# A change to a kernel

A Trainium2 kernel in raw Bass. Each change is traced through the code before it is run; then its result is given, and at the end why.

## The inputs

From the reference program:

~~~python
kernel_name = 'mk_metaformer_d2_conv_nchw256_r4_a02302'
~~~

The reference program's inputs, by name, type and shape:

~~~text
x: float32 [16, 64, 16, 16]
L0_conv_ca_w1: float32 [4, 64]
L0_conv_ca_b1: float32 [4]
L0_conv_ca_w2: float32 [64, 4]
L0_conv_ca_b2: float32 [64]
L0_conv_sa_w: float32 [1, 64, 3, 3]
L0_conv_sa_b: float32 [1]
L0_conv_tp_w1: float32 [4, 64]
L0_conv_tp_b1: float32 [4]
L0_conv_tp_w2: float32 [1, 4]
L0_conv_tp_b2: float32 [1]
L0_ffn_router_w: float32 [8, 64]
L0_ffn_w1: float32 [8, 64, 64]
L0_ffn_b1: float32 [8, 64]
L0_ffn_w2: float32 [8, 64, 64]
L0_ffn_b2: float32 [8, 64]
L1_conv_Wq: float32 [128, 64]
L1_conv_bq: float32 [128]
L1_conv_Wk: float32 [16, 64]
L1_conv_bk: float32 [16]
L1_conv_Wv: float32 [16, 64]
L1_conv_bv: float32 [16]
L1_conv_Wo: float32 [64, 128]
L1_conv_bo: float32 [64]
L1_ffn_Wr: float32 [64, 8]
L1_ffn_br: float32 [8]
L1_ffn_W1: float32 [8, 64, 64]
L1_ffn_b1: float32 [8, 64]
L1_ffn_g1: float32 [8, 64]
L1_ffn_be1: float32 [8, 64]
L1_ffn_m1: float32 [8, 64]
L1_ffn_v1: float32 [8, 64]
L1_ffn_W2: float32 [8, 64, 64]
L1_ffn_b2: float32 [8, 64]
L1_ffn_g2: float32 [8, 64]
L1_ffn_be2: float32 [8, 64]
L1_ffn_m2: float32 [8, 64]
L1_ffn_v2: float32 [8, 64]
L1_ffn_Wo: float32 [8, 64, 64]
L1_ffn_bo: float32 [8, 64]
~~~

## The kernel

This version passes the check below. Parts that the changes do not touch are left out, as marked.

~~~python
from contextlib import ExitStack
import numpy as np
import concourse.bass as bass
from concourse import mybir
F32 = mybir.dt.float32
F32R = mybir.dt.float32r
F16 = mybir.dt.float16
BF16 = mybir.dt.bfloat16
ALU = mybir.AluOpType
ACT = mybir.ActivationFunctionType
AX_X = mybir.AxisListType.X
P = 128
C = 64
B, H, W = 16, 16, 16
N = H * W
HALVES = 2
BH = B // HALVES
COLS = BH * N
Q = 512
NQ = COLS // Q
# ... lines 21 to 23 left out
E = 8
PAIRS = E // 2
HEADS, KD = 8, 16
# ... lines 27 to 30 left out
STEP = 256.0
SCALE = STEP * 2 ** 20
TOP = STEP * 2 ** 23
QUANT = 0.85
POS = np.float32(QUANT) * np.float32(C * N - 1)
LOW = int(np.floor(POS))
W_HIGH = float(np.float32(POS - np.floor(POS)))
W_LOW = float(np.float32(1) - np.float32(W_HIGH))
RANK = C * N - LOW
# ... lines 40 to 47 stand in the diff
H1_TILES = 8
ACT_COLS = 1024
DVE_COLS = COLS - ACT_COLS
def weight_columns():
    return [
        ("center", P), ("mean", P), ("eps", 4), ("tap_th", 40), ("tp_b1", 1), ("tp_w2", P), ("tp_b2", 1),
        ("sa_b", 1), ("tap_sum", P), ("ca_w1", 8), ("ca_b1", 1), ("ca_w2", P), ("ca_b2", 1),
        ("mask8", 8), ("gt_sel", 8), ("ones", 1), ("half_sel", P), ("ident", P), ("group", P),
        ("router", E), ("sel", HALVES * PAIRS * P), ("b2", P), ("w1", PAIRS * P),
        ("b1", PAIRS), ("expert_rank", E), ("w2", PAIRS * C),
# ... lines 58 to 69 left out
def metaformer_kernel(nc, x_dram, weights_dram, out_dram):
    ctx = ExitStack()
    with ctx:
        def sb(name, shape, dt=F32):
            return ctx.enter_context(nc.sbuf_tensor(name, shape, dt))
        def sem(name):
            return ctx.enter_context(nc.semaphore(name))
        WT = sb("weights", [P, NCOL])
        def w(name, rows=slice(0, P), cols=None):
            a, b = AT[name]
            if cols is not None:
                a, b = a + cols.start, a + cols.stop
            return WT[rows, a:b]
        X = sb("x_resid", [P, COLS])
        HID = sb("hidden_of_all_tokens", [P, BH * COLS])
        QX, QT, SW, REL, AB, SQ, XC, RS = (HID[:, i * COLS:(i + 1) * COLS] for i in range(BH))
        T = sb("x_normed", [P, COLS])
        PADDED = sb("taps_padded", [18, FLAT + 2 * LEAD])
        SHIFTED = sb("taps_shifted", [18, FLAT])
        TH = sb("threshold_hidden", [40, COLS])
        U = sb("gated_x", [P, COLS])
        pooled = sb("pooled", [P, BH])
        ca_h = sb("channel_hidden", [8, BH])
        CW = sb("channel_weights", [P, BH])
        thr = sb("threshold", [P, 1])
        thr_half = sb("threshold_less_half_step", [P, 1])
        thr_top = sb("threshold_above", [P, 1])
        step = sb("bit_step", [P, 1])
# ... lines 98 to 108 stand in the diff
        picked1 = sb("kept_picked_max", [P, 2])
        spread2 = sb("picked_spread", [P, 2, GROUP])
        both = sb("order_statistics", [P, 2])
        fail = sb("failed", [P, 1])
        fail_int = sb("failed_any", [1, 1], mybir.dt.int32)
        above = sb("above_max", [P, 1])
        above8 = sb("above_max_spread", [P, 8])
# ... lines 116 to 120 left out
        SEL = sb("share_select", [P, PAIRS * P], BF16)
# ... lines 122 to 125 left out
        TILES = B * N // P
# ... lines 127 to 139 left out
        CT = sb("combine_rows", [P, COLS], BF16)
        G, HS, H2 = (t[:, :].rearrange("p (g q) -> p g q", g=PAIRS) for t in (QT, U, QX))
        EKV = REL[0:4 * KD, :]
        EKVT = AB[:, 0:1024]
        MB = AB[:, 1024:2048].rearrange("p (h b c) -> p h b c", h=HALVES, b=BH)
        BD = H2.rearrange("p g (b n) -> p (g b) n", n=P)
        Q0 = G[:, 0:2]
        QB = HS
        QS = G[:, 2:4]
# ... lines 149 to 169 left out
        fT = sb("f_weights_rows", [E, N])
        FW = SW.rearrange("p (e n) -> p e n", e=E)
        FB = REL[:, 0:N]
        H1 = HID[:, 0:H1_TILES * Q].rearrange("p (t q) -> p t q", q=Q)
        HW = HS
        PS = ctx.enter_context(nc.psum_tensor("ps", [P, 8, Q], F32))
        w_in, w2_in, late_in = sem("weights_in"), sem("weights2_in"), sem("late_weights_in")
        x_in = [sem(f"x_in{q}") for q in range(NQ)]
        xc_ready, xc_copied, sq_ready, var_ready = sem("xc_ready"), sem("xc_copied"), sem("sq_ready"), sem("var_ready")
        ln_taken, rs_ready, t_ready = sem("ln_taken"), sem("rs_ready"), sem("t_ready")
# ... lines 180 to 185 stand in the diff
        u_ready, comp_ready = sem("u_ready"), sem("complement_ready")
        thr_ready, dve_counted, act_counted, counted = sem("thr_ready"), sem("dve_counted"), sem("act_counted"), sem("counted")
        chain_v, chain_g = sem("vector_chain"), sem("gpsimd_chain")
        tail_ready, top_counted, tail_spread = sem("tail_ready"), sem("top_counted"), sem("tail_spread")
        gt_ready, gt_spread = sem("gt_ready"), sem("gt_spread")
        parts_chain, parts_ready = sem("parts_chain"), sem("parts_ready")
        logits_ready, lead_ready, tanh_ready, combine_ready = sem("logits_ready"), sem("lead_ready"), sem("tanh_ready"), sem("combine_ready")
        ct_ready, ct_out, x_added = sem("ct_ready"), sem("ct_out"), sem("x_added")
        z_ready, gelu_done, cb_ready = sem("z_ready"), sem("gelu_done"), sem("cb_ready")
        hs_ready, w2_done = sem("hs_ready"), sem("w2_done")
        y_taken, top_used = sem("y_taken"), sem("top_used")
        kv_ready, kmax_ready, kb_chain, ek_exp, ek_ready = (sem(n) for n in ("kv_ready", "kmax_ready", "kb_chain", "ek_exp", "ek_ready"))
        krec_ready, v_out, ekt_ready, ekt_out = (sem(n) for n in ("krec_ready", "v_out", "ekt_ready", "ekt_out"))
        q_ready, q_biased, qb_ready, qmax_ready, qsub_ready = (sem(n) for n in ("q_ready", "q_biased", "qb_ready", "qmax_ready", "qsub_ready"))
        qexp_ready, qsum_ready, qrec_ready, qn_ready, qs_ready = (sem(n) for n in ("qexp_ready", "qsum_ready", "qrec_ready", "qn_ready", "qs_ready"))
        cx_ready, cx_out, heads_ready, bd_ready, mb_ready, mb_out = (sem(n) for n in ("cx_ready", "cx_out", "heads_ready", "bd_ready", "mb_ready", "mb_out"))
        a_ready, x3_ready = sem("a_ready"), sem("x3_ready")
        bn_chain, bn_rs, fl_ready, fl_chain, fe_ready, fw_ready = (sem(n) for n in ("bn_chain", "bn_rs", "fl_ready", "fl_chain", "fe_ready", "fw_ready"))
        ft_ready, ft_out, fb_ready, fb_out, bias_added = (sem(n) for n in ("ft_ready", "ft_out", "fb_ready", "fb_out", "bias_added"))
        z1_ready, h1_ready, z2_ready = sem("z1_ready"), sem("h1_ready"), sem("z2_ready")
        hw_ready, wo_done = sem("hw_ready"), sem("wo_done")
        diag_ready, a2_ready, wo_in, parts_in, rows_zeroed = sem("diag_ready"), sem("a2_ready"), sem("wo_in"), sem("parts_in"), sem("rows_zeroed")
        c2_ready, c2_out = sem("c2_ready"), sem("c2_out")
        w2s_ready, fbias_ready, fbias_out = sem("w2s_ready"), sem("fbias_ready"), sem("fbias_out")
        low_ready, below_ready, pick_chain, pick_ready, pick_spread, branch_ready = (sem(n) for n in ("low_ready", "below_ready", "pick_chain", "pick_ready", "pick_spread", "branch_ready"))
        warm_ready = sem("warm_ready")
        x4_ready = sem("x4_ready")
        diff_ready, mask_ready, gated_ready, x1_ready = sem("diff_ready"), sem("mask_ready"), sem("gated_ready"), sem("x1_ready")
        out_done = sem("out_done")
        def cols(q, n=Q):
            return slice(q * n, (q + 1) * n)
# ... lines 217 to 220 left out
        class Chain:
            def __init__(self, eng, s):
                self.eng, self.s, self.n = eng, s, 0
            def __call__(self, ins):
                self.n += 1
                ins.then_inc(self.s, 1)
            def wait(self):
                self.eng.wait_ge(self.s, self.n)
# ... lines 229 to 271 left out
        LO, HI = slice(0, C), slice(C, P)
        def keep_clock(pe, ap, bank, n):
            for _ in range(n):
                pe.matmul(PS[:, bank, 0:N], ap[:, 0:P], ap[:, 0:N], start=True, stop=True)
        WARM = 6
        Z_BANK = (0, 5, 6, 1)
        CB_BANK = (2, 7, 4)
        Y_BANK = 3
# ... lines 280 to 287 left out
        def _(sp):
# ... lines 289 to 299 left out
            for h in range(HALVES):
                for k in range(PARTS):
                    at = C * h + E * k
# ... lines 303 to 305 left out
            for b in range(BH):
                if b % 2 == 0:
                    sp.wait_ge(abs_ready, b // 2 + 1)
                g = b * HALVES * GROUP
                sp.dma_start(QT[g:g + HALVES * GROUP, :].rearrange("j (c n) -> j c n", c=C // GROUP), AB[:, b * N:(b + 1) * N]).then_inc(q_in, 16)
# ... lines 311 to 317 left out
            for u in range(NQ):
                sp.wait_ge(x4_ready, 2 * u + 2)
                for h in range(HALVES):
                    sp.dma_start(o_v[h, :, 2 * u:2 * u + 2], X[h * C:(h + 1) * C, cols(u)].rearrange("c (b n) -> c b n", n=N)).then_inc(out_done, 16)
            sp.wait_ge(out_done, 16 * HALVES * NQ)
        @block.tensor
        def _(pe):
            pe.wait_ge(warm_ready, 1)
            keep_clock(pe, XC, 7, 3)
# ... lines 327 to 329 left out
            for q in range(NQ + 3):
# ... lines 331 to 334 left out
                if q == 3:
                    pe.wait_ge(w2_in, 16)
                if q >= 3:
                    pe.wait_ge(xc_copied, NQ)
                    pe.wait_ge(t_ready, q - 2)
                    pe.matmul(PS[0:40, 4 + q - 3], w("tap_th"), T[:, cols(q - 3)], start=True, stop=True).then_inc(taps_ready, 1)
# ... lines 341 to 356 stand in the diff
                pe.wait_ge(taps_out, q + 1)
                pe.matmul(maps(PS[:, 4 + q]), w("tap_sum", slice(0, 18)), padded_maps(SHIFTED, q),
                          start=True, stop=True).then_inc(sw_ready, 1)
            def sum_counts(r):
# ... lines 361 to 376 stand in the diff
            pe.matmul(PS[:, 1, 0:GROUP * KEPT + 2], w("group"), spread[:, :], start=True, stop=True).then_inc(pick_spread, 1)
            pe.wait_ge(pick_ready, 2)
            pe.matmul(PS[:, 2, 0:2 * GROUP], w("group"), spread2[:, :, :].rearrange("p s j -> p (s j)"), start=True, stop=True).then_inc(pick_spread, 1)
            pe.wait_ge(pick_ready, 3)
# ... lines 381 to 387 stand in the diff
                pe.matmul(PS[:, 1, 0:8], w("group"), above8[:, :], start=True, stop=True).then_inc(tail_spread, 1)
                pe.wait_ge(top_counted, 1)
                pe.wait_ge(thr_ready, SEARCH_BITS + 1)
                pe.matmul(PS[:, 0, 0:2], group16[:, :], counts[:, :], start=True, stop=True).then_inc(tail_spread, 1)
            pe.wait_ge(gt_ready, 1)
            pe.matmul(PS[:, 2, 0:BH], w("half_sel"), gt8[:, :], start=True, stop=True).then_inc(gt_spread, 1)
            pe.wait_ge(top_used, 1)
            pe.wait_ge(sw_out, NQ)
# ... lines 396 to 403 left out
            pe.wait_ge(late_in, 16)
            pe.wait_ge(sw_out, NQ)
            def route(q):
                pe.wait_ge(t_ready, NQ + q + 1)
                for j in range(4 * q, 4 * q + 4):
                    for h, rows in enumerate((LO, HI)):
                        last = pe.matmul(PS[:, (4, 7)[h], cols(j, E)], T[rows, cols(j, P)], w("router", rows), start=True, stop=True)
                last.then_inc(logits_ready, 1)
            def moe_up(s):
# ... lines 413 to 417 left out
                for h, rows in enumerate((LO, HI)):
                    z = tile_of(2 * s + h, Z_BANK)
                    for e, out in ((2 * p, LO), (2 * p + 1, HI)):
                        last = pe.matmul(z[out], pair("w1", e, C, rows), T[rows, cols(u)], start=True, stop=True)
                last.then_inc(z_ready, 1)
            def moe_share(s):
# ... lines 424 to 426 left out
                for h, rows in enumerate((LO, HI)):
# ... lines 428 to 430 left out
                    for e, out in enumerate((LO, HI)):
                        last = pe.matmul(cb[out], SEL[rows, cols(2 * p + e, C)], CT[rows, cols(u)], start=True, stop=True)
                    last.then_inc(cb_ready, 1)
            def moe_down(s):
# ... lines 435 to 442 left out
                for h, out in enumerate((LO, HI)):
                    last = pe.matmul(PS[out, Y_BANK], pair("w2", p, C), HID[:, cols(2 * s + h)], start=False, stop=p == PAIRS - 1)
# ... lines 445 to 457 left out
            for g in range(2):
                for j in range(8):
                    last = pe.transpose(PS[:, (2, 7)[g]].bitcast(BF16)[:, cols(j, P)], combine3[:, 16 * g + 2 * j:16 * g + 2 * j + 2].rearrange("p t s -> p (t s)"), ident16[:, :])
# ... lines 461 to 485 left out
            def queries(it):
                if it >= 2:
                    pe.wait_ge(q_biased, it - 1)
                for h in range(HALVES):
                    last = pe.matmul(PS[:, it % 2, cols(h, N)], w("wq", cols=cols(h, P)), T[:, cols(it, N)], start=True, stop=True)
# ... lines 491 to 494 left out
            for g in range(2):
                pe.wait_ge(ek_ready, 2 * g + 2)
                pe.wait_ge(v_out, 2 * g + 2)
                for t in range(8):
                    last = pe.transpose(PS[:, 4 + g, cols(t, 4 * KD)], EKV[:, cols(8 * g + t, P)], w("ident", slice(0, 4 * KD), slice(0, 4 * KD)))
                last.then_inc(ekt_ready, 1)
            pe.wait_ge(ln_taken, 3 * NQ)
            for it in range(BH):
                if it % 4 == 0:
                    pe.wait_ge(ekt_out, it // 4 + 1)
                for jj in range(2):
                    tile = (2 * it + jj) * 4 * KD
                    last = pe.matmul(PS[0:32, 2, cols(it, 32)], EKVT[:, tile + 32:tile + 64], EKVT[:, tile:tile + 32], start=jj == 0, stop=jj == 1)
            last.then_inc(cx_ready, 1)
            pe.wait_ge(cx_out, 1)
            for h in range(HALVES):
                last = pe.matmul(PS[:, 3, cols(h, P)], w("to_heads", slice(0, 32), cols(h, P)),
# ... lines 512 to 515 left out
            for h in range(HALVES):
                pe.wait_ge(bd_ready, h + 1)
                for b in range(BH):
                    last = pe.matmul(PS[:, 4 + h, cols(b, C)], BD[:, h * BH + b], w("wo"), start=True, stop=True)
# ... lines 520 to 522 left out
            for it in range(BH):
# ... lines 524 to 526 left out
                for h in range(HALVES):
                    last = pe.matmul(PS[h * C:(h + 1) * C, 6 + it % 2, 0:N], MB[:, h, it], QS[:, it % 2, cols(h, N)], start=True, stop=True)
# ... lines 529 to 531 left out
            def f_route(q):
                pe.wait_ge(t_ready, 3 * NQ + q + 1)
                for b in (2 * q, 2 * q + 1):
                    for jj in range(2):
                        last = pe.matmul(PS[:, 4, cols(jj, E)], T[:, b * N + jj * P:b * N + (jj + 1) * P], w("f_wr"),
                                         start=b == 0 and jj == 0, stop=b == BH - 1 and jj == 1, skip_group_check=True)
                return last
            for q in range(NQ + 3):
# ... lines 540 to 543 left out
                if q >= 3:
                    last = f_route(q - 3)
            last.then_inc(fl_ready, 1)
            def f_up(s):
                u, p = s // PAIRS, s % PAIRS
                for h, rows in enumerate((LO, HI)):
# ... lines 550 to 552 left out
                    for e, out in ((2 * p, LO), (2 * p + 1, HI)):
                        last = pe.matmul(z[out], pair("f_w1", e, C, rows), T[rows, cols(u)], start=True, stop=True)
# ... lines 555 to 567 left out
            def f_down(s):
# ... lines 569 to 573 left out
                first, final = p == 0, p == PAIRS - 1
# ... lines 575 to 579 left out
            def f_weights_2():
                pe.wait_ge(fw_ready, 1)
                for jj in range(2):
                    last = pe.transpose(PS[0:E, 5, cols(jj, P)], f_logits[:, jj], w("ident"))
# ... lines 584 to 598 left out
            for e in range(E):
                wo = (pair("f_wo", e // 2, C, LO), wo_other[LO, cols(e // 2, C)])[e % 2]
                last = pe.matmul(PS[0:E, 7, 0:P].rearrange("p (d c) -> p d c", d=HALVES), c2_rows[LO, e],
# ... lines 602 to 625 left out
        def _(act):
            x_v = x_dram.rearrange("(h b) c y x -> h c b (y x)", h=HALVES)
            for q in range(NQ):
                act.dma_start(X[C:P, cols(q)].rearrange("c (b n) -> c b n", n=N), x_v[1, :, 2 * q:2 * q + 2]).then_inc(x_in[q], 16)
            act.preload_act_table_set("natural_log_exp_and_others")
            act.wait_ge(w_in, 16)
            for q in range(NQ + 1):
                if q < NQ:
                    ln_act_rstd(act, 0, q, 0)
                if q >= 1:
                    act.wait_ge(t_ready, q)
                    act.activation(AB[:, cols(q - 1)], T[:, cols(q - 1)], ACT.Abs, scale=SCALE).then_inc(abs_ready, 1)
            act.preload_act_table(ACT.Sigmoid)
            act.wait_ge(w2_in, 16)
            act.wait_ge(zeroed, 1)
            for q in range(NQ):
                act.wait_ge(taps_ready, q + 1)
                act.activation(TH[32:40, cols(q)], PS[32:40, 4 + q], ACT.Relu, bias=w("tp_b1", slice(32, 40))).then_inc(th_out, 1)
# ... lines 644 to 660 stand in the diff
                act.wait_ge(thr_ready, r + 1)
# ... lines 662 to 682 stand in the diff
                    act.activation(SQ[:, :], QT[:, :], ACT.Sigmoid, bias=thr_top[:, 0:1], scale=-1.0,
                                   accum_out=counts[:, 1:2]).then_inc(top_counted, 1)
            for q in range(NQ):
                act.wait_ge(diff_ready, 2 * q + 2)
                act.activation(AB[:, cols(q)], AB[:, cols(q)], ACT.Sigmoid, scale=10.0 / SCALE).then_inc(mask_ready, 1)
            act.preload_act_table_set("natural_log_exp_and_others")
            act.wait_ge(below_ready, 1)
            act.wait_ge(late_in, 16)
            act.activation(bn_a[:, :], w("bn_v"), ACT.Ln, bias=w("eps", cols=slice(2, 3))).then_inc(bn_rs, 1)
            act.wait_ge(bn_rs, 1)
            act.activation(bn_a[:, :], bn_a[:, :], ACT.Exp, scale=-0.5).then_inc(bn_rs, 1)
            ln_act(act, 1, 1)
            act.preload_act_table(ACT.Gelu)
            def moe_gelu(s):
                p = s % PAIRS
                act.wait_ge(z_ready, s + 1)
                for t in (2 * s, 2 * s + 1):
                    act.activation(HID[:, cols(t)], tile_of(t, Z_BANK), ACT.Gelu, bias=w("b1", cols=slice(p, p + 1))).then_inc(gelu_done, 1)
# ... lines 701 to 703 left out
            act.activation(lead[:, :], lead[:, :], ACT.Tanh, scale=0.5).then_inc(tanh_ready, 1)
# ... lines 705 to 711 left out
            for q in range(NQ + 2):
                if q < NQ:
                    ln_act_rstd(act, 2, q, 0)
                if q >= 2:
# ... lines 716 to 719 left out
                    for b in (2 * r, 2 * r + 1):
                        act.activation(EKV[0:32, cols(b, N)], PS[0:32, 6 + r % 2, cols(b % 2, N)], ACT.Exp, bias=kbias[:, b:b + 1],
                                       accum_out=ksum[:, b:b + 1]).then_inc(ek_exp, 1)
# ... lines 723 to 737 left out
            act.activation(CTX[:, :], PS[0:32, 2, 0:N], ACT.Copy).then_inc(cx_out, 1)
# ... lines 739 to 749 left out
            def f_h1(s):
# ... lines 751 to 754 left out
                for t in (2 * s, 2 * s + 1):
                    act.activation(H1[:, t % H1_TILES], tile_of(t, Z1_BANK), ACT.Relu, bias=bn_c[:, p:p + 1], scale=bn_a[:, p:p + 1]).then_inc(h1_ready, 1)
# ... lines 757 to 759 left out
            act.activation(f_logits[:, :, :], f_logits[:, :, :], ACT.Exp).then_inc(fe_ready, 1)
            for s in range(1, STEPS):
                f_h1(s)
        @block.vector
        def _(dve):
            dve.memset(XC[:, 0:Q], 0.0).then_inc(warm_ready, 1)
            dve.wait_ge(w_in, 16)
# ... lines 767 to 781 stand in the diff
                    dve.tensor_scalar(XC[:, 0:DVE_COLS], QT[:, 0:DVE_COLS], thr[:, 0:1], None, ALU.is_lt, ALU.add,
                                      accum_out=counts[:, 0:1]).then_inc(dve_counted, 1)
                dve.tensor_scalar(step[:, :], step[:, :], 0.5, None, ALU.mult).then_inc(step_ready, 1)
                dve.wait_ge(step_ready, n)
                dve.scalar_tensor_tensor(thr_half[:, :], step[:, :], -0.5, thr[:, :], ALU.mult, ALU.add).then_inc(half_ready, 1)
            def set_bit(n):
                dve.wait_ge(counted, n)
                dve.tensor_scalar(bit[:, :], PS[:, 0, 0:1], PS[:, 0, 1:2], C * N - RANK + 0.5, ALU.add, ALU.is_lt).then_inc(bit_ready, 1)
                dve.wait_ge(bit_ready, n)
                dve.wait_ge(half_ready, n)
                dve.scalar_tensor_tensor(thr[:, :], bit[:, :], step[:, 0:1], thr_half[:, :], ALU.mult, ALU.add).then_inc(thr_ready, 1)
            def search(first, last):
                count_below(first + 1)
                with dve.Fori(first + 1, last) as r0:
                    r = dve.snap(r0)
# ... lines 797 to 807 stand in the diff
            pick(dve.max(kept[:, :], XC[:, :]))
            pick.wait()
            dve.wait_ge(low_ready, 1)
            pick(dve.tensor_scalar(spread[:, GROUP * KEPT + 1:GROUP * KEPT + 2], kept[:, KEPT - 1:KEPT], low[:, 0:1], None, ALU.is_ge))
            pick(dve.tensor_scalar(below[:, :], kept[:, :], low[:, 0:1], TOP, ALU.is_lt, ALU.mult))
            pick.wait()
            pick(dve.tensor_tensor(kept[:, :], kept[:, :], below[:, :], ALU.max))
            pick.wait()
            dve.tensor_tensor(spread[:, 0:GROUP * KEPT].rearrange("p (g k) -> p g k", k=KEPT), w("mask8").unsqueeze(2).to_broadcast([P, GROUP, KEPT]),
                              kept[:, :].unsqueeze(1).to_broadcast([P, GROUP, KEPT]), ALU.mult).then_inc(pick_ready, 1)
            dve.wait_ge(pick_spread, 1)
            for n in range(2):
                pick(dve.tensor_scalar(aim[:, n:n + 1], PS[:, 1, GROUP * KEPT:GROUP * KEPT + 1], -1.0, float(LOW + n), ALU.mult, ALU.add))
            pick(dve.tensor_tensor(less, PS[:, 1, 0:GROUP * KEPT].unsqueeze(1).to_broadcast([P, KEPT, GROUP * KEPT]),
                                   kept[:, :].unsqueeze(2).to_broadcast([P, KEPT, GROUP * KEPT]), ALU.is_lt))
            pick.wait()
            pick(dve.tensor_reduce(ranks[:, :], less, AX_X, ALU.add))
            pick.wait()
            for n in range(2):
                pick(dve.scalar_tensor_tensor(picked[:, n], ranks[:, :], aim[:, n:n + 1], kept[:, :], ALU.is_le, ALU.mult))
            pick.wait()
            pick(dve.reduce_max(picked1[:, :], picked[:, :, :], AX_X))
# ... lines 830 to 839 stand in the diff
            dve.wait_ge(pick_spread, 3)
            dve.tensor_copy(fail_int[:, :], PS[0:1, 3, 0:1]).then_inc(branch_ready, 1)
# ... lines 842 to 848 stand in the diff
                dve.wait_ge(chain_v, 2)
                dve.wait_ge(comp_ready, 1)
                dve.tensor_tensor_reduce(out=XC[:, :], in0=XC[:, :], in1=QX[:, :], scale=1.0, scalar=0.0, op0=ALU.mult, op1=ALU.max,
                                         accum_out=above[:, :]).then_inc(chain_v, 1)
                dve.wait_ge(chain_v, 3)
                dve.tensor_scalar(above8[:, :], w("mask8"), above[:, 0:1], None, ALU.mult).then_inc(tail_ready, 1)
                dve.wait_ge(tail_spread, 1)
                dve.reduce_max(above[:, :], PS[:, 1, 0:8], AX_X).then_inc(chain_v, 1)
                dve.wait_ge(chain_v, 4)
                dve.tensor_scalar(upper[:, :], above[:, :], -1.0, TOP, ALU.mult, ALU.add).then_inc(chain_v, 1)
                dve.wait_ge(tail_spread, 2)
                dve.tensor_scalar(flag[:, :], PS[:, 0, 1:2], C * N - RANK + 1.5, None, ALU.is_lt).then_inc(chain_v, 1)
                dve.wait_ge(chain_v, 6)
                dve.tensor_tensor(upper[:, :], upper[:, :], thr[:, :], ALU.subtract).then_inc(chain_v, 1)
                dve.wait_ge(chain_v, 7)
                dve.scalar_tensor_tensor(upper[:, :], upper[:, :], flag[:, 0:1], thr[:, :], ALU.mult, ALU.add).then_inc(chain_v, 1)
                dve.tensor_scalar(gt[:, :], thr[:, :], W_LOW, None, ALU.mult).then_inc(chain_v, 1)
                dve.wait_ge(chain_v, 9)
                dve.scalar_tensor_tensor(gt[:, :], upper[:, :], W_HIGH, gt[:, :], ALU.mult, ALU.add).then_inc(chain_v, 1)
# ... lines 868 to 872 left out
            dve.wait_ge(rel_out, NQ)
            dve.wait_ge(q_in, 16 * BH)
            dve.wait_ge(u_ready, NQ)
            for q in range(NQ + 1):
                if q < NQ:
                    for b in (2 * q, 2 * q + 1):
                        c = cols(b, N)
                        dve.scalar_tensor_tensor(AB[:, c], REL[:, c], neg_gt[:, b:b + 1], AB[:, c], ALU.mult, ALU.add).then_inc(diff_ready, 1)
# ... lines 881 to 1029 left out
            dve.tensor_tensor(f_logits[:, :, :], f_logits[:, :, :], f_sum[:, :].unsqueeze(2).to_broadcast([P, 2, E]), ALU.mult).then_inc(fw_ready, 1)
            def f_scale(s):
# ... lines 1032 to 1035 left out
                for t, e in ((2 * s, 2 * p), (2 * s + 1, 2 * p + 1)):
                    dve.scalar_tensor_tensor(HW[:, t % PAIRS].rearrange("p (b n) -> p b n", n=N), tile_of(t, Z2_BANK).rearrange("p (b n) -> p b n", n=N),
                                             neg_c2[:, e:e + 1], FW[:, e].unsqueeze(1).to_broadcast([P, 2, N]), ALU.max, ALU.mult).then_inc(hw_ready, 1)
            def f_add(u):
                dve.wait_ge(wo_done, PAIRS * (u + 1))
                dve.wait_ge(bias_added, 2 * u + 2)
                dve.tensor_tensor(X[:, cols(u)], PS[:, Y2_BANK[0]], X[:, cols(u)], ALU.add).then_inc(x4_ready, 1)
                dve.wait_ge(x4_ready, 2 * u + 1)
                dve.tensor_tensor(X[:, cols(u)], PS[:, Y2_BANK[1]], X[:, cols(u)], ALU.add).then_inc(x4_ready, 1)
            dve.wait_ge(ft_ready, 1)
            dve.tensor_copy(fT[:, :], PS[0:E, 5, 0:N]).then_inc(ft_out, 1)
# ... lines 1047 to 1050 left out
            dve.tensor_copy(FB[:, :], PS[:, Y2_BANK[0], 0:N]).then_inc(fb_out, 1)
# ... lines 1052 to 1054 left out
                if s and s % PAIRS == 0:
                    f_add(s // PAIRS - 1)
            f_add(NQ - 1)
        @block.gpsimd
        def _(pool):
            pool.memset(PADDED[:, :], 0.0).then_inc(zeroed, 1)
            pool.memset(rows32[:, :], 0.0).then_inc(rows_zeroed, 1)
# ... lines 1062 to 1070 stand in the diff
            pool.tensor_tensor(half_ident[:, :], w("ident", cols=LO), w("ident", cols=HI), ALU.add)
            pool.tensor_copy(SEL[:, :], rows32[:, 0:E * C])
            pool.tensor_copy(B2[:, 0], b2_rows).then_inc(parts_chain, 1)
            pool.wait_ge(parts_chain, 1)
            pool.tensor_tensor(b2_rest[:, :], b2_rows, B2[:, 0], ALU.subtract).then_inc(parts_chain, 1)
            pool.wait_ge(parts_chain, 2)
            pool.tensor_copy(B2[:, 1], b2_rest[:, :]).then_inc(parts_chain, 1)
            pool.wait_ge(parts_chain, 3)
# ... lines 1079 to 1089 stand in the diff
            for q in range(NQ):
                pool.tensor_tensor(X[:, cols(q)], X[:, cols(q)], U[:, cols(q)], ALU.add).then_inc(x1_ready, 1)
            for q in range(NQ):
                pool.wait_ge(t_ready, NQ + q + 1)
                pool.wait_ge(x1_ready, q + 1)
                pool.tensor_tensor(X[:, cols(q)], X[:, cols(q)], T[:, cols(q)], ALU.add).then_inc(x_added, 1)
            pool.wait_ge(bn_rs, 2)
            pool.tensor_tensor(bn_a[:, :], bn_a[:, :], w("bn_g"), ALU.mult).then_inc(bn_chain, 1)
            pool.tensor_tensor(bn_c[:, :], w("bn_b"), w("bn_m"), ALU.subtract).then_inc(bn_chain, 1)
            pool.wait_ge(bn_chain, 2)
            pool.tensor_tensor(a2_diag[:, :, :], half_ident[:, :].unsqueeze(1).to_broadcast([P, PAIRS, C]),
                               bn_a[:, PAIRS:].unsqueeze(2).to_broadcast([P, PAIRS, C]), ALU.mult).then_inc(bn_chain, 1)
            pool.tensor_tensor(bn_c[:, :], bn_c[:, :], bn_a[:, :], ALU.mult).then_inc(bn_chain, 1)
            pool.wait_ge(bn_chain, 4)
            pool.tensor_tensor(bn_c[:, :], bn_c[:, :], w("bn_be"), ALU.add).then_inc(bn_chain, 1)
            pool.tensor_scalar(a2_diag[:, :, :], a2_diag[:, :, :], float(C), 0.0, ALU.mult, ALU.add).then_inc(diag_ready, 1)
# ... lines 1106 to 1108 left out
            pool.tensor_scalar(neg_c2[:, :], c2[:, :], -1.0, 0.0, ALU.mult, ALU.add)
# ... lines 1110 to 1112 left out
            for s in range(BH + 1):
                if s < BH:
                    pool.wait_ge(qmax_ready, s + 1)
                    q3 = QB[:, s % 4].rearrange("p (g d) -> p g d", d=KD)
                    pool.tensor_tensor(q3, q3, qmax[:, s % 2].unsqueeze(2).to_broadcast([P, 32, KD]), ALU.subtract).then_inc(qsub_ready, 1)
# ... lines 1118 to 1128 left out
def pack_weights(v):
    a = np.zeros((P, NCOL), np.float32)
    def put(name, rows, value, cols=slice(None)):
# ... lines 1132 to 1137 left out
    group = np.kron(np.eye(P // GROUP), np.ones((GROUP, GROUP))).astype(np.float32)
    put("group", slice(None), group)
    put("mask8", slice(None), np.tile(np.eye(8), (P // 8, 1)))
# ... lines 1141 to 1143 left out
    for h, rows in enumerate(half):
# ... lines 1145 to 1165 left out
        for part, (k_w, k_b) in enumerate((("L1_conv_Wk", "L1_conv_bk"), ("L1_conv_Wv", "L1_conv_bv"))):
            at = slice((2 * part + h) * KD, (2 * part + h + 1) * KD)
# ... lines 1168 to 1201 left out
~~~

## The check

Each version is built for the chip and then run in the instruction-level simulator with its race detector on. The run must end, and the outputs must be finite and agree with the reference within bounds. A version can fail by a data race, a semaphore race, a deadlock, NaN or inf, wrong values, a read of memory that it has not written, or a refusal by the build. The simulator fills memory that was never written with NaN and refuses most reads of bytes that still belong to an earlier tile.

## Change 1, to the kernel above

~~~diff
--- before.py
+++ after.py
@@ -40,8 +40,14 @@
 assert C * N < 4 ** 2 * RANK
 SEARCH = TOP / 2
 SEARCH_BITS = 22
-COARSE_BITS = 12
-WINDOW = 2.5
+SAMPLE = 128
+SAMPLED = 8 * SAMPLE
+SPAN = 2.625
+assert 1 - QUANT > 1 / SPAN ** 2
+LEVELS = (SPAN * SCALE / 9, SPAN * SCALE / 81)
+APART = SCALE / 32
+AIM = LOW + 1.0
+REACH = 6.0
 KEPT = 8
 GROUP = 8
 STEPS = NQ * PAIRS
@@ -98,11 +104,23 @@
         bit = sb("bit_stays", [P, 1])
         counts = sb("partial_counts", [P, 2], F16)
         group16 = sb("group_f16", [P, P], F16)
+        group_b = sb("group_bf16", [P, P], BF16)
+        ladder = sb("threshold_ladder", [P, 2])
+        nth = sb("threshold_number", [P, 1])
+        sampled = sb("sample_counts", [P, 2])
+        under = sb("sample_under", [P, 2], F16)
+        base = sb("interval_base", [P, 3])
+        at = sb("count_at", [P, 4])
+        miss = sb("count_missed", [P, 3])
+        slope = sb("count_slope", [P, 3])
+        reach = sb("window_from", [P, 2])
+        fail0 = sb("failed_below", [P, 1])
         low, high = sb("window_low", [P, 1]), sb("window_high", [P, 1])
         kept = sb("kept_values", [P, KEPT])
         below = sb("kept_below", [P, KEPT])
         spread = sb("kept_spread", [P, GROUP * KEPT + 2])
         less = XC[:, 0:KEPT * GROUP * KEPT].rearrange("p (i j) -> p i j", i=KEPT)
+        spread16 = XC[:, 1024:1024 + SAMPLED // 2].bitcast(BF16)
         ranks = sb("kept_rank", [P, KEPT])
         aim = sb("rank_wanted", [P, 2])
         picked = sb("kept_picked", [P, 2, KEPT])
@@ -180,6 +198,10 @@
         abs_ready, q_in, rounded_ready = sem("abs_ready"), sem("quantile_in"), sem("rounded_ready")
         half_ready, bit_ready = sem("half_ready"), sem("bit_ready")
         step_ready, group_ready = sem("step_ready"), sem("group_ready")
+        spread_out, sample_in, ladder_set, sample_dve, sample_act, under_set, under_sum = (sem(n) for n in (
+            "spread_out", "sample_in", "ladder_set", "sample_dve", "sample_act", "under_set", "under_sum"))
+        base_set, at_set, full_dve, full_act, full_sum, miss_set, slope_set = (sem(n) for n in (
+            "base_set", "at_set", "full_dve", "full_act", "full_sum", "miss_set", "slope_set"))
         zeroed, taps_ready, taps_out, th_out, shifted_in = sem("zeroed"), sem("taps_ready"), sem("taps_out"), sem("th_out"), sem("shifted_in")
         rel_ready, rel_out, sw_ready, sw_out = sem("rel_ready"), sem("rel_out"), sem("sw_ready"), sem("sw_out")
         pooled_ready, ca_ready, ca1_out, cw_ready = (sem(n) for n in ("pooled_ready", "ca_ready", "ca1_out", "cw_ready"))
@@ -341,16 +363,19 @@
             def channel_hidden(_):
                 pe.wait_ge(pooled_ready, 1)
                 pe.wait_ge(xc_copied, NQ)
-                pe.matmul(PS[0:8, 1, 0:BH], w("ca_w1"), pooled[:, :], start=True, stop=True).then_inc(ca_ready, 1)
+                pe.matmul(PS[0:8, 3, 0:BH], w("ca_w1"), pooled[:, :], start=True, stop=True).then_inc(ca_ready, 1)
             def channel_weights(_):
                 pe.wait_ge(ca1_out, 1)
-                pe.matmul(PS[:, 1, 0:BH], w("ca_w2", slice(0, 8)), ca_h[:, :], start=True, stop=True).then_inc(ca_ready, 1)
+                pe.matmul(PS[:, 3, 0:BH], w("ca_w2", slice(0, 8)), ca_h[:, :], start=True, stop=True).then_inc(ca_ready, 1)
             def relative_threshold(q):
-                pe.wait_ge(ln_taken, NQ)
                 pe.wait_ge(th_out, q + 1)
+                if q == 0:
+                    pe.wait_ge(sample_dve, 2)
+                if q == 1:
+                    pe.wait_ge(cw_ready, 1)
                 if q >= 2:
                     pe.wait_ge(rel_out, q - 1)
-                pe.matmul(PS[:, 2 + q % 2], w("tp_w2", slice(32, 40)), TH[32:40, cols(q)], start=True, stop=True).then_inc(rel_ready, 1)
+                pe.matmul(PS[:, (0, 3)[q % 2]], w("tp_w2", slice(32, 40)), TH[32:40, cols(q)], start=True, stop=True).then_inc(rel_ready, 1)
             def spatial_weights(q):
                 pe.wait_ge(shifted_in, 16 * TAPS)
                 pe.wait_ge(th_out, q + 1)
@@ -361,16 +386,35 @@
                 pe.wait_ge(dve_counted, r + 1)
                 pe.wait_ge(act_counted, r + 1)
                 pe.matmul(PS[:, 0, 0:2], group16[:, :], counts[:, :], start=True, stop=True).then_inc(counted, 1)
-            gates = [(channel_hidden, 0), (channel_weights, 0), *((relative_threshold, q) for q in range(NQ)),
-                     *((spatial_weights, q) for q in range(NQ))]
-            pe.wait_ge(group_ready, 1)
+            def sum_under(n):
+                pe.wait_ge(under_set, n + 1)
+                pe.matmul(PS[:, 2, n:n + 1], group16[:, :], under[:, n:n + 1], start=True, stop=True).then_inc(under_sum, 1)
+            def sum_full(n):
+                pe.wait_ge(full_dve, n + 1)
+                pe.wait_ge(full_act, n + 1)
+                if n:
+                    pe.wait_ge(miss_set, n)
+                pe.matmul(PS[:, 2, 2:4], group16[:, :], counts[:, :], start=True, stop=True).then_inc(full_sum, 1)
+            pe.wait_ge(group_ready, 2)
             pe.wait_ge(xc_copied, NQ)
-            for r in range(COARSE_BITS):
-                sum_counts(r)
-                if r < len(gates):
-                    piece, q = gates[r]
-                    piece(q)
-            keep_clock(pe, T, 3, WARM)
+            pe.wait_ge(spread_out, 1)
+            for g in range(2):
+                pe.matmul(PS[:, g], group_b[:, :], spread16[:, cols(g)], start=True, stop=True).then_inc(sample_in, 1)
+            pe.wait_ge(ln_taken, NQ)
+            sum_under(0)
+            channel_hidden(0)
+            sum_under(1)
+            channel_weights(0)
+            relative_threshold(0)
+            sum_full(0)
+            spatial_weights(0)
+            sum_full(1)
+            spatial_weights(1)
+            sum_full(2)
+            spatial_weights(2)
+            spatial_weights(3)
+            for q in range(1, NQ):
+                relative_threshold(q)
             pe.wait_ge(pick_ready, 1)
             pe.wait_ge(below_ready, 1)
             pe.wait_ge(cw_ready, 1)
@@ -381,7 +425,8 @@
             pe.matmul(PS[0:1, 3, 0:1], w("ones"), fail[:, :], start=True, stop=True).then_inc(pick_spread, 1)
             pe.wait_ge(branch_ready, 1)
             with pe.If(pe.value_load(fail_int[0:1, 0:1], min_val=0, max_val=P * P) > 0):
-                with pe.Fori(COARSE_BITS, SEARCH_BITS) as r:
+                pe.wait_ge(rel_out, NQ)
+                with pe.Fori(0, SEARCH_BITS) as r:
                     sum_counts(pe.snap(r))
                 pe.wait_ge(tail_ready, 2)
                 pe.wait_ge(cw_ready, 1)
@@ -644,17 +689,16 @@
                 act.activation(padded_maps(PADDED[:, LEAD:LEAD + FLAT], q), maps(PS[0:18, 4 + q]), ACT.Copy).then_inc(taps_out, 1)
             def relative_threshold(q):
                 act.wait_ge(rel_ready, q + 1)
-                act.activation(REL[:, cols(q)], PS[:, 2 + q % 2], ACT.Sigmoid, bias=w("tp_b2")).then_inc(rel_out, 1)
+                act.activation(REL[:, cols(q)], PS[:, (0, 3)[q % 2]], ACT.Sigmoid, bias=w("tp_b2")).then_inc(rel_out, 1)
             def channel_hidden(_):
                 act.wait_ge(ca_ready, 1)
-                act.activation(ca_h[:, :], PS[0:8, 1, 0:BH], ACT.Relu, bias=w("ca_b1", slice(0, 8)), scale=1.0 / N).then_inc(ca1_out, 1)
+                act.activation(ca_h[:, :], PS[0:8, 3, 0:BH], ACT.Relu, bias=w("ca_b1", slice(0, 8)), scale=1.0 / N).then_inc(ca1_out, 1)
             def channel_weights(_):
                 act.wait_ge(ca_ready, 2)
-                act.activation(CW[:, :], PS[:, 1, 0:BH], ACT.Sigmoid, bias=w("ca_b2")).then_inc(cw_ready, 1)
+                act.activation(CW[:, :], PS[:, 3, 0:BH], ACT.Sigmoid, bias=w("ca_b2")).then_inc(cw_ready, 1)
             def spatial_weights(q):
                 act.wait_ge(sw_ready, q + 1)
                 act.activation(SW[:, cols(q)], PS[:, 4 + q], ACT.Sigmoid, bias=w("sa_b")).then_inc(sw_out, 1)
-            act.wait_ge(rounded_ready, 1)
             act.wait_ge(var_ready, NQ)
             def count_below_act(r0):
                 r = r0 if isinstance(r0, int) else act.snap(r0)
@@ -662,21 +706,42 @@
                 with nc.allow_low_precision(reason="whole numbers up to 2048"):
                     act.activation(SQ[:, 0:ACT_COLS], QT[:, DVE_COLS:COLS], ACT.Sigmoid, bias=thr[:, 0:1], scale=-1.0,
                                    accum_out=counts[:, 1:2]).then_inc(act_counted, 1)
-            gates = [(channel_hidden, 0), (channel_weights, 0), *((relative_threshold, q) for q in range(NQ)),
-                     *((spatial_weights, q) for q in range(NQ))]
-            for r in range(COARSE_BITS):
-                count_below_act(r)
-                if 1 <= r <= len(gates):
-                    piece, q = gates[r - 1]
-                    piece(q)
-            assert len(gates) < COARSE_BITS
+            def sample_below(n):
+                act.wait_ge(sample_in, 2)
+                act.wait_ge(ladder_set, n + 1)
+                act.activation(SQ[:, 0:Q], PS[:, 1], ACT.Sigmoid, bias=ladder[:, n:n + 1], scale=-1.0,
+                               accum_out=sampled[:, 1:2]).then_inc(sample_act, 1)
+            def full_below(n):
+                act.wait_ge(at_set, n + 2)
+                if n:
+                    act.wait_ge(full_sum, n)
+                first = DVE_COLS if n else 0
+                with nc.allow_low_precision(reason="whole numbers up to 2048"):
+                    act.activation(SQ[:, 0:COLS - first], QT[:, first:COLS], ACT.Sigmoid, bias=at[:, n + 1:n + 2], scale=-1.0,
+                                   accum_out=counts[:, 1:2]).then_inc(full_act, 1)
+            sample_below(0)
+            channel_hidden(0)
+            act.wait_ge(under_set, 1)
+            sample_below(1)
+            channel_weights(0)
+            act.wait_ge(rounded_ready, 1)
+            full_below(0)
+            relative_threshold(0)
+            full_below(1)
+            spatial_weights(0)
+            full_below(2)
+            spatial_weights(1)
             act.wait_ge(low_ready, 1)
             act.activation(SQ[:, :], QT[:, :], ACT.Sigmoid, bias=low[:, 0:1], scale=-1.0,
                            accum_out=spread[:, GROUP * KEPT:GROUP * KEPT + 1]).then_inc(below_ready, 1)
+            spatial_weights(2)
+            spatial_weights(3)
+            for q in range(1, NQ):
+                relative_threshold(q)
             act.wait_ge(branch_ready, 1)
             with act.If(act.value_load(fail_int[0:1, 0:1], min_val=0, max_val=P * P) > 0):
                 act.wait_ge(below_ready, 1)
-                with act.Fori(COARSE_BITS, SEARCH_BITS) as r0:
+                with act.Fori(0, SEARCH_BITS) as r0:
                     count_below_act(r0)
                 act.wait_ge(tail_ready, 1)
                 with nc.allow_low_precision(reason="whole numbers up to 2048"):
@@ -767,15 +832,84 @@
             ln_dve(dve, 0)
             dve.wait_ge(t_ready, NQ)
             dve.wait_ge(w2_in, 16)
-            dve.tensor_copy(group16[:, :], w("group")).then_inc(group_ready, 1)
             dve.tensor_reduce(pooled[:, :], T[:, :].rearrange("p (b n) -> p b n", b=BH), AX_X, ALU.add).then_inc(pooled_ready, 1)
-            dve.wait_ge(q_in, 16 * BH)
-            dve.tensor_scalar(QT[:, :], QT[:, :], TOP, TOP, ALU.add, ALU.subtract).then_inc(rounded_ready, 1)
             dve.memset(step[:, :], SEARCH).then_inc(chain_v, 1)
             dve.wait_ge(chain_v, 1)
             dve.memset(thr[:, :], SEARCH / 2 - STEP / 2).then_inc(thr_ready, 1)
+            start = Chain(dve, base_set)
+            dve.wait_ge(late_in, 16)
+            start(dve.tensor_tensor(less[:, 0, 0:E], w("mask8"), w("expert_rank"), ALU.mult))
+            start.wait()
+            start(dve.tensor_reduce(nth[:, :], less[:, 0, 0:E], AX_X, ALU.add))
+            start.wait()
+            dve.tensor_scalar(ladder[:, 0:1], nth[:, :], LEVELS[0], None, ALU.mult).then_inc(ladder_set, 1)
+            start(dve.tensor_scalar(nth[:, :], nth[:, :], LEVELS[1], None, ALU.mult))
+            dve.wait_ge(xc_copied, NQ)
+            dve.wait_ge(q_in, 16 * BH)
+            dve.tensor_tensor(spread16.rearrange("p (g k) -> p g k", k=SAMPLE), w("mask8").unsqueeze(2).to_broadcast([P, GROUP, SAMPLE]),
+                              QT[:, 0:SAMPLE].unsqueeze(1).to_broadcast([P, GROUP, SAMPLE]), ALU.mult).then_inc(spread_out, 1)
+            dve.wait_ge(spread_out, 1)
+            dve.tensor_scalar(QT[:, :], QT[:, :], TOP, TOP, ALU.add, ALU.subtract).then_inc(rounded_ready, 1)
+            def sample_below(n):
+                dve.wait_ge(sample_in, 2)
+                dve.wait_ge(ladder_set, n + 1)
+                dve.tensor_scalar(XC[:, 0:Q], PS[:, 0], ladder[:, n:n + 1], None, ALU.is_lt, ALU.add,
+                                  accum_out=sampled[:, 0:1]).then_inc(sample_dve, 1)
+                dve.wait_ge(sample_dve, n + 1)
+                dve.wait_ge(sample_act, n + 1)
+                dve.tensor_scalar(under[:, n:n + 1], sampled[:, 0:1], sampled[:, 1:2], QUANT * SAMPLED, ALU.add, ALU.is_lt).then_inc(under_set, 1)
+            sample_below(0)
+            dve.wait_ge(under_sum, 1)
+            start.wait()
+            dve.scalar_tensor_tensor(ladder[:, 1:2], PS[:, 2, 0:1], LEVELS[0], nth[:, :], ALU.mult, ALU.add).then_inc(ladder_set, 1)
+            start(dve.tensor_scalar(base[:, 0:1], PS[:, 2, 0:1], LEVELS[0], LEVELS[1] / 2 - APART, ALU.mult, ALU.add))
+            start(dve.tensor_scalar(base[:, 1:2], PS[:, 2, 0:1], LEVELS[0], LEVELS[1] / 2 + APART, ALU.mult, ALU.add))
+            sample_below(1)
+            dve.wait_ge(under_sum, 2)
+            start.wait()
+            for k in range(2):
+                dve.scalar_tensor_tensor(at[:, k:k + 1], PS[:, 2, 1:2], LEVELS[1], base[:, k:k + 1], ALU.mult, ALU.add).then_inc(at_set, 1)
+            def full_below(n):
+                dve.wait_ge(at_set, n + 2 if n else 1)
+                if n:
+                    dve.wait_ge(full_sum, n)
+                last, t = (DVE_COLS, n + 1) if n else (COLS, 0)
+                with nc.allow_low_precision(reason="whole numbers up to 2048"):
+                    dve.tensor_scalar(XC[:, 0:last], QT[:, 0:last], at[:, t:t + 1], None, ALU.is_lt, ALU.add,
+                                      accum_out=counts[:, 0:1]).then_inc(full_dve, 1)
             dve.wait_ge(rounded_ready, 1)
-            dve.wait_ge(xc_copied, NQ)
+            full_below(0)
+            dve.wait_ge(full_sum, 1)
+            dve.tensor_copy(reach[:, :], PS[:, 2, 2:4]).then_inc(slope_set, 1)
+            dve.wait_ge(slope_set, 1)
+            dve.tensor_scalar(slope[:, 0:1], reach[:, 1:2], reach[:, 0:1], 1.0, ALU.subtract, ALU.max).then_inc(slope_set, 1)
+            dve.tensor_scalar(miss[:, 0:1], reach[:, 0:1], -AIM, None, ALU.add).then_inc(miss_set, 1)
+            dve.wait_ge(slope_set, 2)
+            dve.reciprocal(slope[:, 1:2], slope[:, 0:1]).then_inc(slope_set, 1)
+            dve.wait_ge(slope_set, 3)
+            dve.tensor_scalar(slope[:, 2:3], slope[:, 1:2], -2 * APART, None, ALU.mult).then_inc(slope_set, 1)
+            dve.wait_ge(slope_set, 4)
+            dve.wait_ge(miss_set, 1)
+            dve.scalar_tensor_tensor(at[:, 2:3], miss[:, 0:1], slope[:, 2:3], at[:, 0:1], ALU.mult, ALU.add).then_inc(at_set, 1)
+            def missed(n):
+                dve.wait_ge(full_sum, n + 1)
+                dve.tensor_scalar(miss[:, n:n + 1], PS[:, 2, 2:3], PS[:, 2, 3:4], -AIM, ALU.add, ALU.add).then_inc(miss_set, 1)
+                dve.wait_ge(miss_set, n + 1)
+            full_below(1)
+            missed(1)
+            dve.scalar_tensor_tensor(at[:, 3:4], miss[:, 1:2], slope[:, 2:3], at[:, 2:3], ALU.mult, ALU.add).then_inc(at_set, 1)
+            full_below(2)
+            start(dve.scalar_tensor_tensor(base[:, 2:3], slope[:, 2:3], REACH, at[:, 3:4], ALU.mult, ALU.add))
+            start.wait()
+            start(dve.tensor_scalar(base[:, 2:3], base[:, 2:3], TOP, None, ALU.add))
+            missed(2)
+            start.wait()
+            pick = Chain(dve, pick_chain)
+            pick(dve.scalar_tensor_tensor(reach[:, 0:1], miss[:, 2:3], slope[:, 2:3], base[:, 2:3], ALU.mult, ALU.add))
+            pick.wait()
+            dve.tensor_scalar(low[:, :], reach[:, 0:1], TOP, STEP / 2, ALU.subtract, ALU.subtract).then_inc(low_ready, 1)
+            dve.wait_ge(low_ready, 1)
+            pick(dve.scalar_tensor_tensor(high[:, :], slope[:, 2:3], -2 * REACH, low[:, :], ALU.mult, ALU.add))
             def count_below(n):
                 dve.wait_ge(thr_ready, n)
                 with nc.allow_low_precision(reason="whole numbers up to 2048"):
@@ -797,11 +931,6 @@
                     set_bit(r)
                     count_below(dve.snap(r + 1))
                 set_bit(last)
-            search(0, COARSE_BITS)
-            pick = Chain(dve, pick_chain)
-            dve.wait_ge(thr_ready, COARSE_BITS + 1)
-            dve.scalar_tensor_tensor(low[:, :], step[:, :], -0.5, thr[:, :], ALU.mult, ALU.add).then_inc(low_ready, 1)
-            pick(dve.scalar_tensor_tensor(high[:, :], step[:, :], WINDOW - 0.5, thr[:, :], ALU.mult, ALU.add))
             pick.wait()
             pick(dve.scalar_tensor_tensor(XC[:, :], QT[:, :], high[:, 0:1], QT[:, :], ALU.is_lt, ALU.mult))
             pick.wait()
@@ -830,10 +959,13 @@
             pick.wait()
             dve.tensor_tensor(spread2[:, :, :], w("mask8").unsqueeze(1).to_broadcast([P, 2, GROUP]),
                               picked1[:, :].unsqueeze(2).to_broadcast([P, 2, GROUP]), ALU.mult).then_inc(pick_ready, 1)
+            pick(dve.tensor_scalar(fail0[:, :], aim[:, 0:1], 0.0, None, ALU.is_lt))
+            pick.wait()
+            pick(dve.tensor_tensor(fail0[:, :], fail0[:, :], PS[:, 1, GROUP * KEPT + 1:GROUP * KEPT + 2], ALU.add))
             dve.wait_ge(pick_spread, 2)
             pick(dve.reduce_max(both[:, :], PS[:, 2, 0:2 * GROUP].rearrange("p (s j) -> p s j", s=2), AX_X))
             pick.wait()
-            dve.scalar_tensor_tensor(fail[:, :], both[:, 1:2], TOP, PS[:, 1, GROUP * KEPT + 1:GROUP * KEPT + 2], ALU.is_ge, ALU.add).then_inc(pick_ready, 1)
+            dve.scalar_tensor_tensor(fail[:, :], both[:, 1:2], TOP, fail0[:, :], ALU.is_ge, ALU.add).then_inc(pick_ready, 1)
             pick(dve.tensor_scalar(gt[:, :], both[:, 0:1], W_LOW, None, ALU.mult))
             pick.wait()
             pick(dve.scalar_tensor_tensor(gt[:, :], both[:, 1:2], W_HIGH, gt[:, :], ALU.mult, ALU.add))
@@ -842,7 +974,7 @@
             dve.wait_ge(branch_ready, 1)
             pick.wait()
             with dve.If(dve.value_load(fail_int[0:1, 0:1], min_val=0, max_val=P * P) > 0):
-                search(COARSE_BITS, SEARCH_BITS)
+                search(0, SEARCH_BITS)
                 dve.wait_ge(thr_ready, SEARCH_BITS + 1)
                 dve.tensor_scalar(thr_top[:, :], thr[:, :], STEP / 2, None, ALU.add).then_inc(tail_ready, 1)
                 dve.tensor_scalar(XC[:, :], QT[:, :], thr[:, 0:1], None, ALU.is_gt).then_inc(chain_v, 1)
@@ -1062,9 +1194,11 @@
             pool.memset(combine3[:, :, :], 0.0).then_inc(zeroed, 1)
             for q in range(NQ):
                 ln_pool_square(pool, 0, q)
+            pool.wait_ge(w2_in, 16)
+            pool.tensor_copy(group_b[:, :], w("group")).then_inc(group_ready, 1)
+            pool.tensor_copy(group16[:, :], w("group")).then_inc(group_ready, 1)
             pool.wait_ge(rounded_ready, 1)
             pool.tensor_scalar(QX[:, :], QT[:, :], -1.0, TOP, ALU.mult, ALU.add).then_inc(comp_ready, 1)
-            pool.wait_ge(w2_in, 16)
             pool.wait_ge(parts_in, 16 * 2 * HALVES * PARTS)
             b2_rows = rows32[:, E * C:]
             pool.tensor_copy(ident16[:, :], w("ident"))
@@ -1079,11 +1213,12 @@
             pool.tensor_tensor(B2[:, 2], b2_rest[:, :], B2[:, 1], ALU.subtract).then_inc(parts_ready, 1)
             pool.wait_ge(cw_ready, 1)
             pool.wait_ge(t_ready, NQ)
-            pool.wait_ge(sw_out, NQ)
             for q in range(NQ):
                 pool.tensor_tensor(U[:, cols(q)].rearrange("p (b n) -> p b n", n=N), T[:, cols(q)].rearrange("p (b n) -> p b n", n=N),
                                    CW[:, 2 * q:2 * q + 2].unsqueeze(2).to_broadcast([P, 2, N]), ALU.mult).then_inc(chain_g, 1)
+            for q in range(NQ):
                 pool.wait_ge(chain_g, q + 1)
+                pool.wait_ge(sw_out, q + 1)
                 pool.tensor_tensor(U[:, cols(q)], U[:, cols(q)], SW[:, cols(q)], ALU.mult).then_inc(u_ready, 1)
             for q in range(NQ):
                 ln_pool_square(pool, 1, q)
~~~

### Trace

1. The diff, hunk by hunk.
- Constants: COARSE_BITS and WINDOW go; SAMPLE 128, SAMPLED 1024, LEVELS, APART, AIM, REACH come.
- Buffers: small [P,1..4] tiles, `group_b` (256 bytes per partition), `spread16` as a bf16 view of XC[:, 1024:1536].
- Semaphores: 14 new names.
- PE: channel matmuls move from bank 1 to 3; relative_threshold from banks 2/3 to 0/3; sampling uses banks 0 and 1; sum_under and sum_full use bank 2; the 12-trip loop and `keep_clock(pe, T, 3, WARM)` go; the fallback loops start at 0.
- ACT: reads follow those banks; spatial 2, 3 and relative 1..3 now come after the `below_ready` activation.
- DVE: sampling, two ladder stages, three full counts, secant steps, then `low`/`high`; fail0 is added.
- Pool: group copies move here; the U loop is split.

2. Sampling inputs. Could spread16 or group_b be read unwritten? DVE writes 8 x 128 = 1024 bf16 values, exactly 512 fp32 columns of XC, and increments spread_out. PE waits `group_ready, 2` and `spread_out, 1`, then writes [128,512] to banks 0 and 1. Those banks were also used after `xc_copied, NQ` by the old count and channel matmuls. QT is rounded in place only after spread_out 1. Both sources have writers and waits.

3. The `less[:, 0, 0:E]` write to XC[:, 0:8] comes before DVE's `xc_copied` wait. Can a layer-norm reader still hold XC? DVE has already waited `t_ready, NQ`. The normalisation helpers are left out, so their exact reads cannot be followed; no printed line shows a remaining reader. `late_in` guards expert_rank, and the late load's issue lines are left out too; nothing printed makes that load depend on DVE.

4. Ladder arithmetic. LEVELS[0] is SPAN*SCALE/9 and LEVELS[1] a ninth of it. If expert_rank holds 1..8, nth runs over 1..8 in a group and `under` sums to the number of levels below 870.4 of 1024 samples. The packing of expert_rank is left out. Stage 2 adds nth*LEVELS[1], and the base lands mid-interval, minus and plus APART. The DVE part reads bank 0 (512 values), the ACT part bank 1 (512), and sigmoid saturates at this scale. The form is consistent.

5. Reuse of `sampled`, `counts` and `at`. ACT rewrites sampled[:,1] after `under_set, 1`. Full trip 0: DVE needs at_set 1 and counts all of QT at at[:,0]; ACT needs at_set 2 and counts at at[:,1]. Trip 1: both need at_set 3 and full_sum 1, and split the columns at DVE_COLS. Trip 2: at_set 4 and full_sum 2. PE's sum_full(n) waits full_dve and full_act n+1, and miss_set n. Column 2:4 of bank 2 is thus overwritten only after DVE's reads. Same-engine producers are waited for by `start.wait`, slope_set 1..4 and miss_set. No gap.

6. Bank 2, columns 0 and 1. Could sum_under(1) collide with the DVE base reads of PS[:,2,0:1]? PE waits under_set 2. DVE issues that increment after those reads, and VectorE's queue is strict FIFO by the Trainium skill's PSUM page. start=True clears bits, not data, so column 0 keeps its value anyway. sum_full(0) likewise follows the `at` reads through full_dve 1. Closed.

7. Does the interleaving deadlock? PE: under 0, hidden, under 1, weights, relative 0, full 0, spatial 0, full 1, spatial 1, full 2, spatial 2, 3, relative 1..3. ACT: sample 0, hidden, sample 1, weights, full 0, relative 0, full 1, spatial 0, full 2, spatial 1, below, spatial 2, 3, relative 1..3. PE relative(2) needs rel_out 1 and relative(3) needs rel_out 2, both reachable. The first pick matmul needs below_ready, also reachable. No cycle in the printed lines.

8. Bank 0: relative(0) waits sample_dve 2, after DVE's second sample read. relative(2) waits rel_out 1. The fallback's counts write bank 0 only after `pe.wait_ge(rel_out, NQ)`, newly added inside the If. Bank 1: the pick matmul waits below_ready, which ACT reaches after both sample reads of bank 1. The writes named here are covered.

9. Bank 3, in order: channel_hidden after `ln_taken, NQ`; channel_weights after ca1_out 1; relative(1) after cw_ready 1; relative(3) after rel_out 2. Then comes `pe.matmul(PS[0:1, 3, 0:1], w("ones"), fail[:, :], start=True, stop=True)`. Which wait covers ACT's read of PS[:, 3] for relative(3), the one that increments rel_out to 4? The preceding PE waits are pick_ready 1, below_ready 1, cw_ready 1, pick_ready 2 and pick_ready 3.

10. Test each. cw_ready comes long before. below_ready 1 is incremented before ACT issues spatial 2, 3 and relative 1..3. The pick_ready values come from DVE, whose pick block waits pick_chain, low_ready and pick_spread 1 and 2. pick_spread comes from PE, after relative(3) was issued there, with no further rel_out wait. DVE's own `dve.wait_ge(rel_out, NQ)` stands after the fail test. The added `rel_out, NQ` on PE stands inside the If, after this matmul. rel_out 2 proves ACT's reads only through q=1.

11. In the old order ACT did all gates within the twelve rounds, and PE's last act_counted wait covered them before any later bank 3 write. That round loop is removed, and nothing printed replaces it here. So PE's write of partition 0, column 0 of bank 3 and ACT's 512-column read of bank 3 have no order. The Trainium skill's PSUM page says PE-write against ScalarE access on one bank x quadrant must be semaphore guarded. Long DVE work may keep the accesses apart in time, but it supplies no ordering edge.

12. Remaining places: the second pick matmul uses bank 2, last read in missed(2), before pick_ready 2. fail0 reads bank 1 after pick_spread 1, and its consumer follows a pick.wait. The U loop waits chain_g and sw_out q+1 before reading U and SW. The fallback starts with thr set and thr_ready 1; set_bit and half_ready indices start at 1. The new vector operands are SBUF or one PSUM tensor with scalars, and all accumulations to F16 sit under allow_low_precision; `sampled` is fp32.

13. Ranking: the unordered bank 3 pair exists on every run, because both accesses are unconditional. Nothing earlier is certain to fail. The forecast is a data race between ACT's relative_threshold(3) read and PE's fail matmul.

Verdict before the run: it fails with a data race (chance of passing: 7 in 100).

### Result

The version failed with a data race.

~~~text
PsumBankConflict: PSUM bank conflict (core 0): PE WRITE(ps) and the earlier Activation READ(ps) both use PSUM bank 3, partitions 0-31, and nothing orders them: the earlier instruction is Activation instruction #40 and engine PE is only synchronized with Activation instructions through #38.
Prior Instruction I-1159 : ACT Activation wait:S[rel_ready]>=4 out=[dt.float32@hidden_of_all_tokens_set+7680:[[16384, 128], [1, 512]]] in=[dt.float32@ps_set+1536:[[4096, 128], [1, 512]], dt.float32@weights_set+429:[[5273, 128], [1, 1]], 1, 0] func=ActivationFunctionType.Sigmoid  update:S[rel_out]++1
Current Instruction I-208 :  PE Matmult wait:S[pick_ready]>=3 out=[dt.float32@ps_set+1536:[[4096, 1], [1, 1]]] in=[dt.float32@failed_set:[[1, 128], [1, 1]], dt.float32@weights_set+713:[[5273, 128], [1, 1]]] start_tensor_calc=True stop_tensor_calc=True tile_size=(128, 32) tile_position=(0, 0)  update:S[pick_spread]++1
~~~

## Trying a fix

Step 10 found this. Activation #40 is `relative_threshold(3)`: offset 7680 is REL columns 1536 to 2047. PE knows #38, the q=1 activation behind rel_out 2. I-208 is the fail matmul. A wait for rel_out 4 must precede it on both branch paths.

~~~diff
--- before.py
+++ after.py
@@ -423,4 +423,5 @@
             pe.matmul(PS[:, 2, 0:2 * GROUP], w("group"), spread2[:, :, :].rearrange("p s j -> p (s j)"), start=True, stop=True).then_inc(pick_spread, 1)
             pe.wait_ge(pick_ready, 3)
+            pe.wait_ge(rel_out, NQ)
             pe.matmul(PS[0:1, 3, 0:1], w("ones"), fail[:, :], start=True, stop=True).then_inc(pick_spread, 1)
             pe.wait_ge(branch_ready, 1)
~~~

The wait orders ACT's reads of banks 0 and 3 before the fail matmul and all later PE writes. It cannot deadlock: PE has issued relative(3), and ACT reaches its fourth rel_out increment before waiting for branch_ready. The wait inside the If becomes redundant. What remains is a hidden fault later: left-out layer-norm lines, or the new window missing its values. Those make failure possible but less likely than a pass. Chance of passing: 85 in 100.

The patched version passed the check.

The pass confirms that a wait for all four `rel_out` increments closes the bank 3 conflict and deadlocks nothing; the patched version was not run on a chip. It is a cure and no wider than needed, since the fourth increment belongs to the conflicting read.

## Why change 1 failed

The deciding rule is in the message and in the Trainium skill's PSUM page: accesses by two engines to one bank and quadrant need a semaphore between them. Before the change, PE's wait for `act_counted` 12 covered the read, because ACT made it right after round 6. By that page an overlap on a chip raises `PSUM_COLLISION` and can corrupt the read. How often the timing would overlap was not run.

The trace in hindsight. Steps 9 to 11 decided it, and they hold: they listed PE's waits before the `fail` matmul and found none that covers the fourth `rel_out` increment. Steps 3 and 4 rested on left-out lines, the normalisation helpers and the packing of `expert_rank`. The patched version adds only the one wait and passed, so neither makes the check fail for the tested inputs. That does not prove the ladder arithmetic, because the fallback search inside the `If` can supply the result when the window misses. The trace named no second fault.

To carry over. When interleaved work moves out of a loop whose per-round waits covered it, list for each later access by another engine to the same PSUM bank and quadrant the wait, direct or through other waits, that proves the moved work's access complete. A wait that stands only inside a following conditional does not cover a write before it.
